# A change to a kernel

A Trainium2 kernel in raw Bass. Each change is traced through the code before it is run; then its result is given, and at the end why.

## The inputs

From the reference program:

~~~python
kernel_name = 'mk_decoder_preln_d1_seqx_r2_8773e6'
~~~

The reference program's inputs, by name, type and shape:

~~~text
x: float32 [8, 100, 512]
ctx_1024: float32 [8, 722, 512]
mask_SxS2_ik0: int32 [100, 722]
L0_attn_Wg: float32 [512, 512]
L0_attn_bg: float32 [512]
L0_attn_Wv: float32 [512, 512]
L0_attn_bv: float32 [512]
L0_attn_Wd: float32 [512, 512]
L0_attn_bd: float32 [512]
L0_xattn_Wq: float32 [512, 512]
L0_xattn_Wk: float32 [512, 512]
L0_xattn_Wv: float32 [512, 512]
L0_ffn_w_gate: float32 [2048, 512]
L0_ffn_w_up: float32 [2048, 512]
L0_ffn_w_down: float32 [512, 2048]
~~~

## The kernel

This version passes the check below. Parts that the changes do not touch are left out, as marked.

~~~python
from contextlib import ExitStack
import concourse.bass as bass
from concourse import mybir
ALU = mybir.AluOpType
ACT = mybir.ActivationFunctionType
AX = mybir.AxisListType
F32 = mybir.dt.float32
BF16 = mybir.dt.bfloat16
I16 = mybir.dt.int16
I32 = mybir.dt.int32
U8 = mybir.dt.uint8
F32R = mybir.dt.float32r
P = 128
# ... lines 14 to 16 left out
def decoder_layer(nc, x, ctx_rows, ctx_cols, mask, WgT, bg, WvT, bv, WdT, bd, Wq, Wk, WxvT,
                  w_gateT, w_upT, w_downT, out):
    B, S, D = x.shape
    T = ctx_rows.shape[1]
    I = w_gateT.shape[1]
    KD = D // P
    KI = I // P
    HB = B // 2
    NT = B - 1
    SMALL = HB - 1
    ROWS = [P] * NT
    ROWS[SMALL] = B * S - (NT - 1) * P
    GROUPS = P // ROWS[SMALL]
    START = [sum(ROWS[:t]) for t in range(NT + 1)]
# ... lines 31 to 33 left out
    TILES = [range(0, SMALL), range(SMALL, NT)]
    PAD = P - ROWS[SMALL]
    TT = (T + P - 1) // P
    TR = T - (TT - 1) * P
    TH = T // 2
    NC = I // 512
    QC = I * D // P // 2048
    SCALE = float(D) ** -0.5
    assert T % 2 == 0 and TH < 512 and max(HALF) <= 512
    ROW_PARTS = ((P, 0, 3), (P, 3, TT - 1), (TR, TT - 1, TT))
# ... lines 44 to 50 stand in the diff
        def sb(name, shape, dt):
            return ctx.enter_context(nc.sbuf_tensor(name, shape, dt))
        def sem(name):
            return ctx.enter_context(nc.semaphore(name))
        w_gate = sb("w_gate", [P, KD, I], BF16)
        w_up = sb("w_up", [P, KD, I], BF16)
        w_down = sb("w_down", [P, KI, D], BF16)
        x1 = sb("x1", [P, NT, D], F32)
        maskbias = sb("maskbias", [P, T], F32)
        ident = sb("ident", [P, P], F32)
        ident_b = sb("ident_b", [P, P], BF16)
        ones = sb("ones", [P, P], F32)
        sel = sb("sel", [P, GROUPS, P // GROUPS], F32)
# ... lines 64 to 78 left out
        am, ra, s127, fac, cf0, hm, ha, hr, hsc = (col[:, i:i + 1] for i in range(5, 14))
        sg, cf, fo = ([col[:, i:i + 1], col[:, i + 1:i + 2]] for i in (14, 16, 18))
# ... lines 81 to 110 left out
        r_raw = region(32768)
# ... lines 112 to 150 left out
        ctx_raw = [r_w.at("ctx_raw0", [P, TT, D], F32)]
        ctxT_lo = r_w.at("ctxT_lo", [P, KD, T], F32R, over=r_w.start)
        ctx_lo = [r_w.at("ctx_lo0", [P, TT, D], F32R, over=ctx_at)]
# ... lines 154 to 157 left out
        ctx_hi = r_w.at("ctx_hi", [P, TT, D], F32R)
# ... lines 159 to 173 left out
        ys = r_m.at("ys", [P, D], F32)
        yT_hi = [r_m.at(f"yT_hi{i}", [P, KD, P], F32R) for i in range(2)]
        yT_lo = [r_m.at(f"yT_lo{i}", [P, KD, P], F32R) for i in range(2)]
# ... lines 177 to 183 stand in the diff
        part = hid[:, 512:512 + D]
        hidT = r_raw.at("hidT", [P, KI, P], BF16)
        res = [r_raw.at(f"res{i}", [P, D], F32) for i in range(2)]
# ... lines 187 to 189 left out
        psS = ctx.enter_context(nc.psum_tensor("psS", [P, 2, 512], F32))
        bank = [psS[:, 0, :], psS[:, 1, :]]
        bank += [ctx.enter_context(nc.psum_tensor(f"bank{i}", [P, 512], F32))[:, :] for i in range(2, 8)]
        psT, psY = bank[6], bank[7]
        psTb, psTi = psT.bitcast(BF16), psT.bitcast(I16)
# ... lines 195 to 205 left out
        stored = [sem(f"stored{i}") for i in range(2)]
# ... lines 207 to 217 left out
        hT_ready = sem("hT_ready")
# ... lines 219 to 229 left out
        tanh_ready = sem("tanh_ready")
# ... lines 231 to 236 left out
        sel_step = sem("sel_step")
        sel_ready = sem("sel_ready")
        scan_turned = sem("scan_turned")
        x1_ready = sem("x1_ready")
# ... lines 241 to 243 left out
        wstep = sem("wstep")
# ... lines 245 to 247 left out
        q_mm = sem("q_mm")
# ... lines 249 to 251 left out
        ctxT_hi_ready = [sem(f"ctxT_hi_ready{i}") for i in range(2)]
# ... lines 253 to 258 stand in the diff
        p_ready = sem("p_ready")
        p_turned = sem("p_turned")
        PT_hi_ready = sem("PT_hi_ready")
        PT_ready = sem("PT_ready")
# ... lines 263 to 279 left out
        up_mm = sem("up_mm")
        t_ready = sem("t_ready")
        pg_ready = sem("pg_ready")
        up_copied = sem("up_copied")
        hid_ready = sem("hid_ready")
        hid_ready_p = sem("hid_ready_p")
        hq_step = sem("hq_step")
        small_step = sem("small_step")
        max_last_ready = sem("max_last_ready")
        hsc_ready = sem("hsc_ready")
        hqi_ready = sem("hqi_ready")
        hqi_ready_a = sem("hqi_ready_a")
        hid_turned = sem("hid_turned")
        hidT_ready = sem("hidT_ready")
        part_mm = sem("part_mm")
        part_ready = sem("part_ready")
        down_mm = sem("down_mm")
# ... lines 297 to 306 stand in the diff
        def raw_chunk(m, c):
# ... lines 308 to 314 left out
        def gu_bank(f, c):
            if f == NT - 1:
                return ((bank[0], bank[1]), (bank[2], bank[4]), (bank[3], bank[5]), (bank[0], bank[1]))[c]
            return bank[2 + c % 2], bank[4 + c % 2]
        def h3_bank(f):
            return bank[0] if f == NT - 1 else bank[2]
        def piece(n):
# ... lines 322 to 330 stand in the diff
            if n != SMALL:
                return t[:, :, over]
            return t.rearrange("p k (g r) -> p k g r", g=GROUPS)[:, :, :, over]
# ... lines 334 to 338 left out
        def y_parts(b):
            cut = START[b] - b * S if b > 0 else 0
            parts = []
            if b > 0:
                parts.append((b - 1, slice(ROWS[b - 1] - cut, ROWS[b - 1]), slice(0, cut)))
            if b < NT:
# ... lines 345 to 351 stand in the diff
            return t.bitcast(F32)
        block = ctx.enter_context(nc.Block())
        @block.sync
        def _(sp):
# ... lines 356 to 389 left out
            def next_cols(b, hf):
                sp.wait_ge(s_mm[hf], 1 if b == 2 else b)
                load_cols(ctxT_raw, b, hf, ctxT_in[hf])
            def next_rows(b):
# ... lines 394 to 399 stand in the diff
            for par in range(2):
                sp.sem_inc(stored[par], 16)
            sp.wait_ge(sru_mm, 6 * KD)
# ... lines 403 to 421 left out
                next_cols(b + 2, 1)
# ... lines 423 to 429 stand in the diff
            pool.memset(ident_b[:, :], 0.0).then_inc(id_zero, 1)
# ... lines 431 to 450 left out
            def cols_lo(b, hf):
                t0, t1 = TW[hf]
                pool.wait_ge(ctxT_hi_ready[hf], b - WHOLE + 1)
                pool.tensor_tensor(ctxT_lo[:, :, t0:t1], ctxT_raw[:, :, t0:t1], as_f32(ctxT_hi[:, :, t0:t1]),
# ... lines 455 to 460 stand in the diff
                                       ALU.subtract).then_inc(ctx_ready, 1)
# ... lines 462 to 496 left out
        def _(pe):
            pe.wait_ge(consts, 2)
            def mm3(dst, w_hi, w_lo, x_hi, x_lo, start, stop):
                pe.matmul(dst, w_lo, x_hi, start=start, stop=False)
# ... lines 501 to 507 stand in the diff
                    t = pe.transpose(bk[:, k * w:(k + 1) * w], hst[n % 2][0:w, cols_of(k)], ident[0:w, 0:w])
                t.then_inc(h_turned, 1)
            def m_product(k):
                pe.wait_ge(*((qk_in[k], 32) if k == 0 else (qk_ready, 2 * k)))
                for t in range(KD):
                    if k == 0:
                        mm = pe.matmul(bank[t][:, 0:D], w_q[:, k, cols_of(t)], w_k[:, k, :], start=True, stop=False)
                    else:
                        mm = mm3(bank[t][:, 0:D], qk_hi[:, k - 1, 0, cols_of(t)], w_q_lo[:, k, cols_of(t)],
# ... lines 517 to 519 left out
            def sru(j, i0=0, i1=3, k0=0, k1=KD):
                h, e = divmod(j, KD)
                for i in range(i0, i1):
# ... lines 523 to 526 left out
                    elif h == 0:
                        pe.wait_ge(w_ready_p, 3 * (e - 1) + i + 1)
                    if j < 2:
# ... lines 530 to 537 stand in the diff
                    if k1 == KD:
                        mm.then_inc(sru_mm, 1)
            def turn_scan(j):
                h, e = divmod(j, KD)
                bk = bank[6 + e % 2]
                pe.wait_ge(scan_ready, j + 1)
# ... lines 544 to 557 stand in the diff
                    if h == 0:
# ... lines 559 to 568 stand in the diff
                pe.matmul(wall[m], ones[:, :], wsum[:, m, :], start=True, stop=True).then_inc(wall_ready, 1)
            for _ in range(16):
                pe.matmul(psT[:, 0:P], ident[:, :], ident[:, :], start=True, stop=True)
# ... lines 572 to 579 left out
            pe.wait_ge(hT_ready, SMALL)
            for j in range(2 * KD - 1):
                if j == KD:
# ... lines 583 to 603 stand in the diff
            turn_rows(NT + 2)
# ... lines 605 to 612 stand in the diff
                    if b == 1:
                        pe.wait_ge(ctxT_whole_in[hf], 16)
                    elif b < WHOLE:
                        pe.wait_ge(ctxT_in[hf], 16 * (b // 2 + 1))
                    else:
# ... lines 618 to 625 stand in the diff
                    if b == 0:
                        pe.wait_ge(q_ready, k + 1)
                    if b < WHOLE:
                        mm = pe.matmul(psS[0:S, hf, 0:t1 - t0], qT[:, k, b * S:(b + 1) * S], ctxT_whole[b][:, k, t0:t1],
                                       start=(k == 0), stop=(k == KD - 1))
                    else:
                        mm = mm3(psS[0:S, hf, 0:t1 - t0], qs_hi[b % 2][:, k, :], qs_lo[b % 2][:, k, :],
# ... lines 633 to 643 left out
            def pv(b, parts=(0, 1, 2)):
                if 0 in parts:
# ... lines 646 to 648 left out
                    elif b > 1:
                        pe.wait_ge(x2_ready, b - 1)
                    if b < WHOLE:
# ... lines 652 to 659 stand in the diff
                        else:
                            mm = mm3(psY[0:S, :], PT_hi[0:r, j, :], PT_lo[0:r, j, :], ctx_hi[0:r, j, :], ctx_lo[b % 2][0:r, j, :],
# ... lines 662 to 671 left out
            def xv(t):
                n, par = P, t % 2
                pe.wait_ge(yT_ready, 2 * t + 2)
                for k in range(KD):
                    mm = mm3(psY[0:n, :], yT_hi[par][:, k, 0:n], yT_lo[par][:, k, 0:n], wx_hi[:, k, :], wx_lo[:, k, :],
                             k == 0, k == KD - 1)
                mm.then_inc(xv_mm, 1)
            def turn_q3(f, prev):
                n = ROWS[f]
                pe.wait_ge(q3_ready, f + 1)
                if prev:
                    pe.wait_ge(hidT_ready, 2 * f)
                elif f == 0:
                    pe.wait_ge(yT_ready, 3)
# ... lines 686 to 707 stand in the diff
                f, n = SMALL, ROWS[SMALL]
                pe.wait_ge(h3T_ready, f + 1)
# ... lines 710 to 716 stand in the diff
                pe.wait_ge(hqi_ready, SMALL + 1)
                for k in range(512 // P):
                    t = pe.transpose(to.bitcast(BF16)[:, cols_of(k)], hqi[:, cols_of(k)].bitcast(BF16), ident_b[:, :])
                t.then_inc(hid_turned, 2)
# ... lines 721 to 733 left out
            def turn_hid(f, half, to):
                n = ROWS[f]
                pe.wait_ge(*((hqi_ready_a, f - NT + 3) if half == 1 and f >= NT - 2 else (hqi_ready, f + 1)))
                if half == 1 and f < NT - 2:
                    pe.wait_ge(yT_ready, 2 * (f + 2) + 1)
                for i in range(KI // 2):
                    k = half * KI // 2 + i
                    t = pe.transpose(to.bitcast(BF16)[:, i * n:(i + 1) * n], hqi[0:n, cols_of(k)].bitcast(BF16), ident_b[0:n, 0:n])
                t.then_inc(hid_turned, 1)
            def down(f, to, k0=0, k1=KI):
                n = ROWS[f]
# ... lines 745 to 758 stand in the diff
                    down(f - 1, bank[5])
                scores(b + 1, 0, 0, KD - 1)
# ... lines 761 to 766 left out
                else:
                    for c in range(NC):
                        gate_up(f, c)
                pv(b)
# ... lines 771 to 790 stand in the diff
            q_rows(1, KD // 2, KD)
            pv(0)
            scores(1, 0)
            turn_y(0)
# ... lines 795 to 802 stand in the diff
            pe.wait_ge(wx_ready, 1)
# ... lines 804 to 818 stand in the diff
            turn_p(b)
            turn_hid(f - 1, 1, psT)
# ... lines 821 to 824 left out
            down(f - 1, bank[5], KI // 2, KI - 5)
            pe.wait_ge(h3T_ready, f + 1)
# ... lines 827 to 844 stand in the diff
                h = half_of(n)
                act.wait_ge(h_turned, n + 1)
                act.activation(hT_hi[h][:, :, piece(n)[2]], turned(n), ACT.Copy).then_inc(hT_hi_ready, 1)
# ... lines 848 to 870 left out
            def weight_abs(m, c):
                if c == 0:
                    act.wait_ge(raw_in[m], 16 if m != 1 else 16 * QC)
                if m == 2 and c == 0:
                    act.wait_ge(rounded, QC + 1)
                if m == 2 and c >= 2:
                    act.wait_ge(wabs, ABS_COUNT[m] - 4 + c - 1)
                act.activation(tern_chunk(m, c % 2 if m == 2 else c), raw_chunk(m, c), ACT.Abs, accum_out=wsum[:, m, c:c + 1]).then_inc(wabs, 1)
# ... lines 879 to 890 left out
            for j in range(2 * KD - 1):
# ... lines 892 to 900 left out
# ... lines 901 to 907 stand in the diff
            rows_hi(NT + 1)
# ... lines 909 to 914 stand in the diff
                act.wait_ge(s_mm[hf], b)
                act.activation(ctxT_hi[:, :, t0:t1], ctxT_raw[:, :, t0:t1], ACT.Copy).then_inc(ctxT_hi_ready[hf], 1)
# ... lines 917 to 928 left out
            def softmax(b, first=False):
                act.wait_ge(nmax_ready, b + 1)
                if not first:
                    act.wait_ge(p_turned, b)
                act.activation(pr[0:S, :], sm[0:S, :], ACT.Exp, bias=nmax, scale=SCALE, accum_out=rsum).then_inc(p_ready, 1)
# ... lines 934 to 941 left out
            def scale_y(b, first=False):
                act.wait_ge(pv_mm, b + 1)
                act.wait_ge(rinv_ready, b + 1)
                if not first:
                    act.wait_ge(y_turned, b)
                act.activation(ys[0:S, :], psY[0:S, :], ACT.Copy, scale=rinv).then_inc(ys_ready, 1)
            def y_hi(b):
                act.wait_ge(y_turned, b + 1)
                if b >= 2:
                    act.wait_ge(xv_mm, b - 1)
                for t, cols, here in y_parts(b):
                    act.activation(in_groups(yT_hi[t % 2], t, cols), for_groups(psT[:, 0:KD * S].rearrange("p (k s) -> p k s", k=KD)[:, :, here], t),
                                   ACT.Copy).then_inc(yT_hi_ready, 1)
            def tanh_gate(f, c, par, first=False):
                if c == 0:
                    act.wait_ge(sg_ready, f + 1)
                act.wait_ge(gate_mm, NC * f + c + 1)
                if not (first and c < 2):
                    act.wait_ge(pg_ready, NC * f + c - 1)
                act.activation(tt[c % 2][:, :], gu_bank(f, c)[0], ACT.Tanh, scale=sg[par]).then_inc(t_ready, NC if f == SMALL else 1)
            def copy_up(n):
                f, c = BY_POOL[n]
                if n == 0:
                    act.wait_ge(s_mm[1], B)
                act.wait_ge(up_mm, NC * f + c + 1)
                if n >= 2:
                    act.wait_ge(hid_ready_p, n - 1)
                act.activation(ups[n % 2][0:ROWS[f], :], gu_bank(f, c)[1][0:ROWS[f], :], ACT.Copy).then_inc(up_copied, 1)
            def round_second(f, src):
# ... lines 971 to 973 left out
                act.activation(hqi[0:n, I // 2:I], src[0:n, I // 2:I], ACT.Copy, scale=hsc[0:n, :]).then_inc(hqi_ready_a, 1)
            def copy_hid(f, half, at):
                act.wait_ge(hid_turned, 2 * f + half + 1)
# ... lines 977 to 985 stand in the diff
                act.activation(hidT[:, 0:512 // P, :], at.bitcast(I16)[:, 0:512].rearrange("p (k s) -> p k s", s=P),
                               ACT.Copy).then_inc(hidT_ready, 2)
            def copy_part(at):
                act.wait_ge(part_mm, 1)
# ... lines 990 to 996 stand in the diff
# ... lines 997 to 999 left out
# ... lines 1000 to 1014 stand in the diff
                    softmax(b + 1)
                    copy_hid(f, 0, bank[3])
# ... lines 1017 to 1049 left out
            y_hi(2)
            for c in range(1, NC):
# ... lines 1052 to 1058 stand in the diff
            p_hi(b)
# ... lines 1060 to 1080 stand in the diff
                rows, t, _ = piece(b)
# ... lines 1082 to 1131 left out
            def add_scan(j):
                h, e = divmod(j, KD)
                dve.wait_ge(scan_turned, j + 1)
                t0, t1 = TILES[h].start, TILES[h].stop
                if j == KD:
                    dve.wait_ge(copies_in, 16 * (GROUPS - 1))
                bk = bank[6 + e % 2][:, 0:(t1 - t0) * P].rearrange("s (t e) -> s t e", e=P)
                v = x1[:, t0:t1, cols_of(e)]
                dve.scalar_tensor_tensor(v, bk, 0.5, v, ALU.mult, ALU.add).then_inc(x1_ready, 1)
            def weight_abs(m, c):
                dve.wait_ge(raw_in[m], 16 if m != 1 else 16 * QC)
                dve.tensor_reduce(wsum[:, m, c:c + 1], raw_chunk(m, c), AX.X, ALU.add, apply_absolute_value=True).then_inc(wabs_v, 1)
# ... lines 1144 to 1189 left out
            for j in range(2 * KD - 1):
                if j == KD + 1:
# ... lines 1192 to 1202 stand in the diff
                    normalise(SMALL + 2)
                    rows_lo(SMALL + 1)
                    normalise(SMALL + 3)
                    weight_abs(0, 2)
                if j == 1:
# ... lines 1208 to 1218 stand in the diff
                        ln_stats(NT + b, b)
# ... lines 1220 to 1269 left out
            def ln3_mean(f, par):
                n, n0 = P, LN3 * f
                dve.wait_ge(x2_ready, f + 1)
                dve.bn_stats(stats[0:n, 0, :], x2[par][0:n, :]).then_inc(ln3_step, 1)
                dve.wait_ge(ln3_step, n0 + 1)
# ... lines 1275 to 1287 stand in the diff
                dve.tensor_scalar(am[0:n, :], am[0:n, :], CLIP_EPS, None, ALU.max).then_inc(ln3_step, 1)
                dve.wait_ge(ln3_step, n0 + 4)
# ... lines 1290 to 1299 left out
                dve.tensor_scalar(cf0[0:n, :], fac[0:n, :], gu_inv[0:n, 0:1], 0.5, ALU.mult, ALU.mult).then_inc(ln3_step, 1)
                dve.wait_ge(ln3_step, n0 + 8)
                dve.tensor_scalar(cf[par][0:n, :], cf0[0:n, :], fac[0:n, :], None, ALU.mult).then_inc(ln3_step, 1)
# ... lines 1303 to 1311 stand in the diff
                hc = hid[0:n, c * 512:(c + 1) * 512]
                dve.wait_ge(t_ready, NC * f + c + 1)
                dve.scalar_tensor_tensor(hc, tt[c % 2][0:n, :], 1.0, gu_bank(f, c)[0][0:n, :], ALU.add, ALU.mult).then_inc(pg_ready, 1)
# ... lines 1315 to 1333 left out
            def scale_small(f, par):
# ... lines 1335 to 1344 left out
                dve.wait_ge(hq_step, n0 + 2)
                dve.reciprocal(hr[:, :], ha[:, :]).then_inc(hq_step, 1)
                dve.wait_ge(hq_step, n0 + 3)
# ... lines 1348 to 1356 stand in the diff
                dve.wait_ge(hid_ready, NC * f + c + 1)
                dve.tensor_reduce(hm4[0:n, c:c + 1], hid[0:n, c * 512:(c + 1) * 512], AX.X, ALU.max,
                                  apply_absolute_value=True).then_inc(hq_step, 1)
            def last_gate(f, c):
                n = ROWS[f]
                dve.wait_ge(t_ready, NC * f + c + 1)
                if f == NT - 1 and c == 0:
                    dve.wait_ge(s_mm[1], B)
                dve.scalar_tensor_tensor((hid_last if f == NT - 1 else hid)[0:n, c * 512:(c + 1) * 512], tt[c % 2][0:n, :], 1.0,
                                         gu_bank(f, c)[0][0:n, :], ALU.add, ALU.mult).then_inc(pg_ready, 1)
# ... lines 1367 to 1376 left out
            def hidden_scale(f, par):
# ... lines 1378 to 1386 left out
                dve.wait_ge(hq_step, n0 + 2)
                dve.reciprocal(hr[0:n, :], ha[0:n, :]).then_inc(hq_step, 1)
# ... lines 1389 to 1394 stand in the diff
                hidden_scale(f, par)
                dve.wait_ge(hsc_ready, f + 1)
# ... lines 1397 to 1410 left out
            def result(f, at=bank[5]):
                n, par = ROWS[f], f % 2
                dve.wait_ge(down_mm, f + 1)
                dve.wait_ge(hq_step, HQ * f + (HQ - NC if f == NT - 1 else HQ))
                dve.wait_ge(stored[par], 16 * (f // 2 + 1))
                dve.scalar_tensor_tensor(res[par][0:n, :], at[0:n, :], fo[par][0:n, :], x2[par][0:n, :], ALU.mult, ALU.add).then_inc(res_ready, 1)
# ... lines 1417 to 1419 left out
            def both(b, f):
# ... lines 1421 to 1424 left out
                result(f - 1)
# ... lines 1426 to 1431 stand in the diff
                    hidden_all(f)
# ... lines 1433 to 1446 left out
            rows_lo(n + 1)
# ... lines 1448 to 1457 stand in the diff
            weight_round(1, 2)
# ... lines 1459 to 1465 left out
            dve.wait_ge(wx_hi_ready, 1)
# ... lines 1467 to 1472 stand in the diff
            softmax_max(1, 1)
# ... lines 1474 to 1495 left out
            b, f, last = B - 1, NT - 2, NT - 1
# ... lines 1497 to 1501 left out
            y_lo(b, 0)
# ... lines 1503 to 1540 stand in the diff
    from concourse import mybir as _mybir
# ... lines 1542 to 1575 left out
~~~

## The check

Each version is built for the chip and then run in the instruction-level simulator with its race detector on. The run must end, and the outputs must be finite and agree with the reference within bounds. A version can fail by a data race, a semaphore race, a deadlock, NaN or inf, wrong values, a read of memory that it has not written, or a refusal by the build. The simulator fills memory that was never written with NaN and refuses most reads of bytes that still belong to an earlier tile. The race detector takes semaphore waits and drains, with what follows from them, as order. Queue order serves between TensorE's matmuls and transposes, except in the row-tile case below; on another engine it does not order a compute instruction's write after an earlier compute instruction's read, whatever the distance. It also counts as data races, when nothing orders them, two engines on one PSUM bank and 32-partition quadrant, reads included; two matmuls from different row tiles of one tiling mode into one bank and quadrant; and two Pool instructions in which different Q7 cores both read or both write the same 16 partitions, the cores being counted from each operand's start partition. A wait on an engine's compute instruction covers its earlier compute instructions. Most reads of SBUF or PSUM bytes last written under another tensor's name are refused, padding included.

## Change 1, to the kernel above

~~~diff
--- before.py
+++ after.py
@@ -44,7 +44,6 @@
     ABS_AT = {1: [(0, 0), (0, 1)], 2: [(0, 3), (1, 0), (1, 1)], 3: [(1, 2), (1, 3)]}
     ABS_COUNT = [3, 7, 11]
     ROUND_AT = {2: [(0, 0), (0, 1)], 3: [(0, 2), (0, 3)], 4: [(1, 0)], 5: [(1, 1)]}
-    TOTAL_AT = {3: 0, 5: 1}
     WHOLE = 3
     assert QC == 4 and KD == 4 and HB == 4
     with ExitStack() as ctx:
@@ -177,7 +176,7 @@
         r_raw.back()
         x2 = [r_raw.at(f"x2{i}", [P, D], F32) for i in range(2)]
         q3i = r_raw.at("q3i", [P, D], I16)
-        h3T = r_raw.at("h3T", [P, KD, P], BF16)
+        h3T = [r_raw.at(f"h3T{i}", [P, KD, P], BF16) for i in range(2)]
         tt = [r_raw.at(f"tt{i}", [P, 512], F32) for i in range(2)]
         hid = r_raw.at("hid", [P, I], F32)
         hqi = r_raw.at("hqi", [P, I], I16)
@@ -253,6 +252,7 @@
         ctxT_ready = [sem(f"ctxT_ready{i}") for i in range(2)]
         ctx_hi_ready = sem("ctx_hi_ready")
         ctx_ready = sem("ctx_ready")
+        ctx_ready_v = sem("ctx_ready_v")
         s_mm = [sem(f"s_mm{i}") for i in range(2)]
         sm_ready = sem("sm_ready")
         nmax_ready = sem("nmax_ready")
@@ -297,10 +297,12 @@
         res_ready = sem("res_ready")
         passed = sem("passed")
         LN3 = 9
+        HID_PARTS = [0, KI // 4, KI // 2]
         HQ = NC + 4
         TW = [(0, T // 2 + T // 2 % 2), (T // 2 + T // 2 % 2, T)]
         PT_PARTS = ((0, P, 3), (3, P, TT - 4), (TT - 1, TR, 1))
-        BY_POOL = [(NT - 2, 2), (NT - 2, 3), (NT - 1, 0), (NT - 1, 1), (NT - 1, 2)]
+        BY_POOL = [(NT - 2, 0), (NT - 2, 1), (NT - 2, 2), (NT - 2, 3), (NT - 1, 0), (NT - 1, 1), (NT - 1, 2)]
+        LAST_PART = (SMALL + 2, 2)
         tern = [w_gate, w_up, w_down]
         wall = [bank[5][:, 0:QC], bank[5][:, 0:QC], psT[:, 0:QC]]
         over_down = w_down[:, :, :].rearrange("p a b -> p (a b)").bitcast(F32)
@@ -322,9 +324,11 @@
             t = n % NT
             c0 = START[t] - (CUT if t >= SMALL else 0)
             return slice(0, ROWS[t]), t, slice(c0, c0 + ROWS[t])
+        def turn_bank(n):
+            return bank[6 + (n + n // NT) % 2]
         def turned(n):
             w = ROWS[n % NT]
-            return bank[6 + n % 2][:, 0:KD * w].rearrange("p (k s) -> p k s", k=KD)
+            return turn_bank(n)[:, 0:KD * w].rearrange("p (k s) -> p k s", k=KD)
         def half_of(n):
             return int(n % NT >= SMALL)
         def in_groups(t, n, over):
@@ -345,7 +349,7 @@
                 parts.append((b, slice(0, S - cut), slice(cut, S)))
             return parts
         def p_bank(b, i):
-            return bank[2 + i] if b == 1 else bank[i]
+            return bank[2 + i] if b in (1, 2) else bank[i]
         def cols_of(e):
             return slice(e * P, (e + 1) * P)
         def as_f32(t):
@@ -394,6 +398,13 @@
                 sp.wait_ge(pv_mm, b - 1)
                 load_rows(ctx_raw[b % 2], b)
             def store(f):
+                if f == NT - 1:
+                    for half in range(2):
+                        over = slice(half * D // 2, (half + 1) * D // 2)
+                        sp.wait_ge(res_ready, f + half + 1)
+                        sp.dma_start(out.rearrange("b s d -> (b s) d")[START[f]:START[f + 1], over],
+                                     res[f % 2][0:ROWS[f], over]).then_inc(stored[f % 2], 16)
+                    return
                 sp.wait_ge(res_ready, f + 1)
                 sp.dma_start(out.rearrange("b s d -> (b s) d")[START[f]:START[f + 1], :],
                              res[f % 2][0:ROWS[f], :]).then_inc(stored[f % 2], 16)
@@ -423,7 +434,7 @@
             for f in range(B - 5, NT):
                 store(f)
             for par in range(2):
-                sp.wait_ge(stored[par], 16 * ((NT + 1 - par) // 2 + 1))
+                sp.wait_ge(stored[par], 16 * ((NT + 1 - par) // 2 + 1 + int(par == (NT - 1) % 2)))
         @block.gpsimd
         def _(pool):
             pool.memset(ident[:, :], 0.0).then_inc(id_zero, 1)
@@ -455,6 +466,8 @@
                                    ALU.subtract).then_inc(ctxT_ready[hf], 1)
             def rows_lo(b, par, parts=(0, 1, 2)):
                 for n in parts:
+                    if (b, n) == LAST_PART:
+                        continue
                     r, j0, j1 = ROW_PARTS[n]
                     pool.wait_ge(ctx_hi_ready, 3 * (b - WHOLE) + n + 1)
                     pool.tensor_tensor(ctx_lo[par][0:r, j0:j1, :], ctx_raw[par][0:r, j0:j1, :], as_f32(ctx_hi[0:r, j0:j1, :]),
@@ -501,7 +514,7 @@
                 pe.matmul(dst, w_hi, x_lo, start=False, stop=False)
                 return pe.matmul(dst, w_hi, x_hi, start=False, stop=stop)
             def turn_rows(n):
-                bk = bank[6 + n % 2]
+                bk = turn_bank(n)
                 w = ROWS[n % NT]
                 pe.wait_ge(h_ready, n + 1)
                 for k in range(KD):
@@ -530,8 +543,8 @@
                         pe.wait_ge(m_ready, min(3 * j + i + 1, KD))
                     elif k0 == 0:
                         pe.wait_ge(tanh_ready, 3 * (j - 2) + i + 1)
-                    if i == 2 and j in TOTAL_AT:
-                        pe.wait_ge(wstep, 3 * TOTAL_AT[j] + 1)
+                    if i == 2 and j in (3, 5):
+                        pe.wait_ge(wstep, 1 if j == 3 else 4)
                     for k in range(k0, k1):
                         mm = mm3(bank[3 * (j % 2) + i][:, 0:HALF[h]], w_hi[:, i, k, cols_of(e)], w_lo[:, i, k, cols_of(e)],
                                  hT_hi[h][:, k, :], hT_lo[h][:, k, :], k == 0, k == KD - 1)
@@ -544,14 +557,14 @@
                 if j < 2:
                     pe.wait_ge(hT_ready, NT - e % 2)
                 elif j >= 2 * KD - 2:
-                    pe.wait_ge(hT_ready, NT + 2 + e % 2)
+                    pe.wait_ge(hT_ready, NT + 3 - e % 2)
                 elif j >= 2:
                     pe.wait_ge(x1_ready, j - 1)
                 for i, n in enumerate(TILES[h]):
                     stop = PAD + piece(n)[2].stop
                     t = pe.transpose(bk[:, cols_of(i)], scanT[:, e, stop - P:stop], ident[:, :])
                 t.then_inc(scan_turned, 1)
-            def q_rows(h, t0, t1):
+            def q_rows(h, t0, t1, k0=0, k1=KD):
                 if t0 == 0:
                     pe.wait_ge(hT_ready, NT + TILES[h].stop)
                 for t in range(t0, t1):
@@ -559,10 +572,11 @@
                         pe.wait_ge(tanh_ready, 3 * (2 * KD - 2) + t + 1)
                     elif t == 0:
                         pe.wait_ge(q_ready, KD)
-                    for k in range(KD):
+                    for k in range(k0, k1):
                         mm = mm3(bank[2 * h + t][:, 0:HALF[h]], M_hi[:, k, cols_of(t)], M_lo[:, k, cols_of(t)],
                                  hT_hi[h][:, k, :], hT_lo[h][:, k, :], k == 0, k == KD - 1)
-                    mm.then_inc(q_mm, 1)
+                    if k1 == KD:
+                        mm.then_inc(q_mm, 1)
             def weight_total(m):
                 pe.wait_ge(wabs, ABS_COUNT[m])
                 pe.wait_ge(wabs_v, 1)
@@ -583,21 +597,27 @@
                     pe.wait_ge(hT_ready, NT)
                 sru(j, 0, 1)
                 if j == 3:
+                    sru(j, 1, 2)
+                    pe.wait_ge(tanh_ready, 3 * (j - 2) + 3)
+                    weight_total(0)
                     turn_scan(0)
                     turn_scan(1)
-                if j in TOTAL_AT:
-                    pe.wait_ge(tanh_ready, 3 * (j - 2) + 3)
-                    weight_total(TOTAL_AT[j])
-                sru(j, 1, 3)
+                    sru(j, 2, 3)
+                else:
+                    if j == 5:
+                        pe.wait_ge(tanh_ready, 3 * (j - 2) + 3)
+                        weight_total(1)
+                    sru(j, 1, 3)
                 if j == 1 or j == 2:
                     for n in (SMALL + 2 * j - 2, SMALL + 2 * j - 1):
                         pe.wait_ge(hT_ready, n - 1)
                         turn_rows(n)
                 elif j > 2:
                     turn_scan(j - 1)
-            pe.wait_ge(x1_ready, KD + 2)
+            pe.wait_ge(x1_ready, KD + 1)
             turn_rows(NT)
             sru(2 * KD - 1, 0, 1)
+            pe.wait_ge(x1_ready, KD + 2)
             turn_rows(NT + 1)
             sru(2 * KD - 1, 1, 2)
             pe.wait_ge(hT_ready, NT + 1)
@@ -605,8 +625,10 @@
             sru(2 * KD - 1, 2, 3)
             turn_scan(2 * KD - 2)
             q_rows(0, 0, 1)
+            q_rows(0, 1, 2, 0, KD // 2)
             turn_scan(2 * KD - 1)
-            q_rows(0, 1, KD)
+            q_rows(0, 1, 2, KD // 2, KD)
+            q_rows(0, 2, KD)
             def scores(b, hf, k0=0, k1=KD):
                 t0, t1 = TW[hf]
                 if k0 == 0:
@@ -618,8 +640,11 @@
                         pe.wait_ge(ctxT_ready[hf], b - WHOLE + 1)
                 if k0 == 0 and b == 2:
                     pe.wait_ge(sm_ready, 3 + hf)
-                elif k0 == 0 and hf == 0 and b > 0:
-                    pe.wait_ge(*((PT_hi_ready, 3 * b) if b <= WHOLE else (PT_ready, 3 * (b - WHOLE))))
+                elif k0 == 0 and hf == 0 and b in (1, WHOLE):
+                    if b == 1:
+                        pe.wait_ge(PT_hi_ready, 3)
+                elif k0 == 0 and hf == 0 and b > WHOLE:
+                    pe.wait_ge(PT_ready, 3 * (b - WHOLE))
                 if k0 == 0 and hf == 0 and b >= WHOLE:
                     pe.wait_ge(qs_ready, b - WHOLE + 1)
                 for k in range(k0, k1):
@@ -652,8 +677,10 @@
                         pe.wait_ge(ctx_in[b % 2], 32 * (b // 2 + 1))
                 for n in parts:
                     r, j0, j1 = ROW_PARTS[n]
-                    if b >= WHOLE:
-                        pe.wait_ge(ctx_ready, 3 * (b - WHOLE) + n + 1)
+                    if (b, n) == LAST_PART:
+                        pe.wait_ge(ctx_ready_v, 1)
+                    elif b >= WHOLE:
+                        pe.wait_ge(ctx_ready, 3 * (b - WHOLE) + n + (0 if b > LAST_PART[0] else 1))
                     for j in range(j0, j1):
                         if b < WHOLE:
                             mm = pe.matmul(psY[0:S, :], PT_whole[0:r, j, :], ctx_whole[b][0:r, j, :], start=(j == 0), stop=(j == TT - 1))
@@ -686,22 +713,27 @@
                 for k in range(KD):
                     t = pe.transpose(psTb[:, k * n:(k + 1) * n], q3i[0:n, cols_of(k)].bitcast(BF16), ident_b[0:n, 0:n])
                 t.then_inc(q3_turned, 1)
-            def gate_up(f, c):
+            def gate_up(f, c, halfway=None):
                 n, first, last = ROWS[f], f == 0, f == NT - 1
                 if first and c == 0:
                     pe.wait_ge(tern_ready, 2 * QC)
                 if c == 0:
                     pe.wait_ge(h3T_ready, f + 1)
-                if c >= 2 and not last:
+                if c >= 2 and f < NT - 2:
                     pe.wait_ge(hid_ready, NC * f + c - 1)
+                elif c >= 2 and not last:
+                    pe.wait_ge(pg_ready, NC * f + c - 1)
+                    pe.wait_ge(up_copied, c - 1)
                 if c >= 1 and last:
                     pe.wait_ge(pg_ready, NC * f + c - 2)
-                    pe.wait_ge(up_copied, c)
+                    pe.wait_ge(up_copied, c + 2)
                 for i, (w, done) in enumerate(((w_gate, gate_mm), (w_up, up_mm))):
                     if c == 1 and i == 1 and not (first or last):
                         pe.wait_ge(res_ready, f)
                     for k in range(KD):
-                        mm = pe.matmul(gu_bank(f, c)[i][0:n, :], h3T[:, k, 0:n], w[:, k, c * 512:(c + 1) * 512],
+                        if halfway is not None and i == 1 and k == KD // 2:
+                            halfway()
+                        mm = pe.matmul(gu_bank(f, c)[i][0:n, :], h3T[f % 2][:, k, 0:n], w[:, k, c * 512:(c + 1) * 512],
                                        start=(k == 0), stop=(k == KD - 1))
                     mm.then_inc(done, 1)
             def gate_up_small():
@@ -710,7 +742,7 @@
                 for i, (w, done) in enumerate(((w_gate, gate_mm), (w_up, up_mm))):
                     for k in range(KD):
                         for g in range(GROUPS):
-                            mm = pe.matmul(gu_bank(f, 0)[i][g * n:(g + 1) * n, :], h3T[:, k, 0:n], w[:, k, g * 512:(g + 1) * 512],
+                            mm = pe.matmul(gu_bank(f, 0)[i][g * n:(g + 1) * n, :], h3T[f % 2][:, k, 0:n], w[:, k, g * 512:(g + 1) * 512],
                                            start=(k == 0), stop=(k == KD - 1))
                     mm.then_inc(done, NC)
             def turn_hid_small(to):
@@ -745,14 +777,28 @@
                 if f == 0:
                     pe.wait_ge(tern_ready, 3 * QC)
                 for i in range(k0, k1):
-                    if i % (KI // 2) == 0:
+                    if f == NT - 2 and i in HID_PARTS:
+                        pe.wait_ge(hidT_ready, 2 * f + HID_PARTS.index(i) + 1)
+                    elif i % (KI // 2) == 0:
                         pe.wait_ge(hidT_ready, 2 * f + 1 + i // (KI // 2))
                     mm = pe.matmul(to[0:n, :], hidT[:, i, 0:n], w_down[:, i, :], start=(i == 0), stop=(i == KI - 1))
                 if k1 == KI:
                     mm.then_inc(down_mm, 1)
+            def down_last(to):
+                n = ROWS[NT - 1]
+                for half in range(2):
+                    over = slice(half * D // 2, (half + 1) * D // 2)
+                    for i in range(KI):
+                        if half == 0 and i in HID_PARTS:
+                            pe.wait_ge(hidT_ready, 2 * (NT - 2) + 3 + HID_PARTS.index(i) + 1)
+                        mm = pe.matmul(to[0:n, over], hidT[:, i, 0:n], w_down[:, i, over], start=(i == 0), stop=(i == KI - 1))
+                    mm.then_inc(down_mm, 1)
             def both(b, f):
                 turn_p(b)
+                if b == WHOLE:
+                    turn_hid(f - 1, 0, bank[3])
                 if f - 1 == SMALL:
+                    turn_hid_small(bank[3])
                     down_small(bank[5])
                 else:
                     turn_hid(f - 1, 1, psT)
@@ -771,20 +817,22 @@
                 scores(b + 1, 1, 0, KD // 2)
                 turn_y(b)
                 scores(b + 1, 1, KD // 2, KD)
-                if f == SMALL:
-                    turn_hid_small(bank[3])
-                else:
+                if f != SMALL:
                     turn_hid(f, 0, bank[3])
                 xv(b - 1)
+            n = NT + SMALL
             scores(0, 0, 0, KD - 1)
-            for n in (NT + SMALL, NT + SMALL + 1):
-                pe.wait_ge(x1_ready, 2 * KD)
-                turn_rows(n)
+            pe.wait_ge(x1_ready, 2 * KD)
+            turn_rows(n)
             scores(0, 0, KD - 1, KD)
-            for n in (NT + SMALL + 2, NT + SMALL + 3):
-                pe.wait_ge(hT_ready, n - 1)
-                turn_rows(n)
-            scores(0, 1)
+            turn_rows(n + 1)
+            scores(0, 1, 0, 1)
+            pe.wait_ge(hT_ready, n + 1)
+            turn_rows(n + 2)
+            scores(0, 1, 1, 2)
+            pe.wait_ge(hT_ready, n + 2)
+            turn_rows(n + 3)
+            scores(0, 1, 2, KD)
             q_rows(1, 0, KD // 2)
             weight_total(2)
             turn_p(0)
@@ -795,8 +843,9 @@
             scores(1, 1)
             scores(2, 0)
             turn_p(1)
+            scores(2, 1, 0, 1)
             pv(1)
-            scores(2, 1, 0, KD // 2)
+            scores(2, 1, 1, KD // 2)
             pe.wait_ge(yT_ready, 1)
             turn_y(1)
             scores(2, 1, KD // 2, KD)
@@ -804,15 +853,15 @@
             xv(0)
             turn_p(2)
             scores(3, 0)
-            pv(2)
+            pv(2, (0, 1))
             turn_q3(0, False)
+            pv(2, (2,))
             gate_up(0, 0)
             turn_y(2)
             for c in range(1, NC):
                 gate_up(0, c)
             scores(3, 1)
             xv(1)
-            turn_hid(0, 0, bank[3])
             for b in range(3, B - 1):
                 both(b, b - 2)
             b, f, last = B - 1, NT - 2, NT - 1
@@ -827,18 +876,19 @@
             turn_y(b)
             down(f - 1, bank[5], KI - 5, KI)
             xv(last)
-            for c in range(NC):
+            for c in range(NC - 1):
                 gate_up(f, c)
-            turn_q3(last, False)
+            gate_up(f, NC - 1, lambda: turn_q3(last, False))
             for c in range(NC):
                 gate_up(last, c)
-            pe.wait_ge(pg_ready, NC * last + 2)
-            turn_hid(f, 0, bank[2])
+            turn_hid(f, 0, psY)
             turn_hid(f, 1, psT)
-            down(f, psY)
+            pe.wait_ge(up_copied, 6)
+            down(f, bank[4])
             turn_hid(last, 0, bank[3])
             turn_hid(last, 1, psT)
-            down(last, bank[5])
+            pe.wait_ge(up_copied, 7)
+            down_last(bank[5])
         @block.scalar
         def _(act):
             def rows_hi(n):
@@ -901,7 +951,6 @@
                 if j == 2 * KD - 2:
                     rows_hi(NT)
                     weight_abs(2, 0)
-                    weight_abs(2, 1)
                 for m, c in ABS_AT.get(j, ()):
                     weight_abs(m, c)
             sru_tanh(2 * KD - 1, 0, 1)
@@ -909,6 +958,7 @@
             sru_tanh(2 * KD - 1, 1, 2)
             rows_hi(NT + 2)
             sru_tanh(2 * KD - 1, 2, 3)
+            weight_abs(2, 1)
             def cols_hi(b, hf):
                 t0, t1 = TW[hf]
                 act.wait_ge(ctxT_in[hf], 16 * b)
@@ -977,9 +1027,16 @@
                 n = ROWS[f]
                 if half == 0 and f > 0:
                     act.wait_ge(down_mm, f)
-                act.activation(hidT[:, half * KI // 2:(half + 1) * KI // 2, 0:n],
-                               at.bitcast(I16)[:, 0:KI // 2 * n].rearrange("p (k s) -> p k s", s=n),
-                               ACT.Copy).then_inc(hidT_ready, 1)
+                k0, pieces = half * KI // 2, 2 if f >= NT - 2 and half == 0 else 1
+                w = KI // 2 // pieces
+                for i in range(pieces):
+                    act.activation(hidT[:, k0 + i * w:k0 + (i + 1) * w, 0:n],
+                                   at.bitcast(I16)[:, i * w * n:(i + 1) * w * n].rearrange("p (k s) -> p k s", s=n),
+                                   ACT.Copy).then_inc(hidT_ready, 1)
+            def round_small():
+                act.wait_ge(hsc_ready, SMALL + 1)
+                act.wait_ge(hid_turned, 2 * SMALL)
+                act.activation(hqi[:, 0:512], hid[:, 0:512], ACT.Copy, scale=hsc).then_inc(hqi_ready, 1)
             def copy_hid_small(at):
                 act.wait_ge(hid_turned, 2 * SMALL + 2)
                 act.wait_ge(down_mm, SMALL)
@@ -990,7 +1047,10 @@
                 act.activation(part, at, ACT.Copy).then_inc(part_ready, 1)
             def both(b, f):
                 p_hi(b)
+                if b == WHOLE:
+                    copy_hid(f - 1, 0, bank[3])
                 if f - 1 == SMALL:
+                    copy_hid_small(bank[3])
                     copy_part(bank[5])
                 else:
                     copy_hid(f - 1, 1, psT)
@@ -1000,15 +1060,19 @@
                 cols_hi(b + 1, 1)
                 for c in range(1 if f == SMALL else NC):
                     tanh_gate(f, c, f % 2)
+                if f == SMALL:
+                    scale_y(b)
+                    round_small()
+                    y_hi(b)
+                    cols_hi(b + 2, 0)
+                    softmax(b + 1)
+                    return
                 if b < B - 2:
                     cols_hi(b + 2, 0)
                 scale_y(b)
                 y_hi(b)
                 if b < B - 2:
-                    if f == SMALL:
-                        copy_hid_small(bank[3])
-                    else:
-                        copy_hid(f, 0, bank[3])
+                    copy_hid(f, 0, bank[3])
                     softmax(b + 1)
                 else:
                     ctx_rows_hi(b + 1, (0,))
@@ -1052,7 +1116,6 @@
                 tanh_gate(0, c, 0, first=True)
             cols_hi(4, 0)
             softmax(3)
-            copy_hid(0, 0, bank[3])
             for b in range(3, B - 1):
                 both(b, b - 2)
             b, f, last = B - 1, NT - 2, NT - 1
@@ -1060,21 +1123,18 @@
             copy_hid(f - 1, 1, psT)
             scale_y(b)
             y_hi(b)
-            tanh_gate(f, 0, f % 2)
-            tanh_gate(f, 1, f % 2)
-            for c in range(2, NC):
+            for c in range(NC):
                 tanh_gate(f, c, f % 2)
-                copy_up(c - 2)
+                copy_up(c)
             for c in range(NC):
                 tanh_gate(last, c, last % 2)
                 if c < NC - 1:
-                    copy_up(c + 2)
+                    copy_up(NC + c)
             round_second(f, hid)
-            copy_hid(f, 0, bank[2])
+            copy_hid(f, 0, psY)
             copy_hid(f, 1, psT)
             round_second(last, hid_last)
             copy_hid(last, 0, bank[3])
-            copy_hid(last, 1, psT)
         @block.vector
         def _(dve):
             def ln_stats(n, b):
@@ -1192,11 +1252,10 @@
                     dve.wait_ge(rstd_ready, 3)
                     normalise(NT)
                 if j == 2 * KD - 2:
-                    add_scan(j - 1)
                     rows_lo(NT)
                     normalise(NT + 2)
-                if j + 1 in TOTAL_AT:
-                    weight_scale(TOTAL_AT[j + 1])
+                if j == 4:
+                    weight_scale(1)
                 sru_scan(j)
                 if j == 0:
                     rows_lo(SMALL)
@@ -1208,11 +1267,13 @@
                     rows_lo(SMALL + 2)
                     rows_lo(SMALL + 3)
                 if j == 2:
+                    weight_scale(0)
                     add_scan(0)
                 if 2 <= j < 2 * KD - 2:
                     add_scan(j - 1)
                 if j == KD + 1:
                     normalise(NT + 1)
+                    add_scan(j)
                 if j == KD:
                     dve.wait_ge(x1_ready, KD)
                     for b in TILES[0]:
@@ -1275,13 +1336,19 @@
                 dve.sem_inc(passed, 1)
                 dve.bn_aggr(mv[0:n, 0, :], stats[0:n, 0, :]).then_inc(mv3_ready, 1)
             def ln3_quant(f, par):
+                ln3_norm(f, par)
+                ln3_round(f, par)
+            def ln3_norm(f, par):
                 n, n0 = P, LN3 * f
                 h3 = h3_bank(f)
                 if f == 0:
-                    dve.wait_ge(PT_hi_ready, 6)
+                    dve.wait_ge(PT_hi_ready, 9)
                 dve.wait_ge(rstd3_ready, f + 1)
                 dve.tensor_scalar(h3[0:n, :], x2[par][0:n, :], mv[0:n, 0, 0:1], rstd[0:n, 0:1],
                                   ALU.subtract, ALU.mult).then_inc(ln3_step, 1)
+            def ln3_round(f, par):
+                n, n0 = P, LN3 * f
+                h3 = h3_bank(f)
                 dve.wait_ge(ln3_step, n0 + 2)
                 dve.tensor_reduce(am[0:n, :], h3[0:n, :], AX.X, ALU.max, apply_absolute_value=True).then_inc(ln3_step, 1)
                 dve.wait_ge(ln3_step, n0 + 3)
@@ -1303,9 +1370,9 @@
             def copy_q3(f):
                 n = ROWS[f]
                 dve.wait_ge(q3_turned, f + 1)
-                if f > 0:
-                    dve.wait_ge(up_mm, NC * f)
-                dve.tensor_scalar(h3T[:, :, 0:n], psTi[:, 0:KD * n].rearrange("p (k s) -> p k s", k=KD), 127.0, -128.0,
+                if f > 1:
+                    dve.wait_ge(up_mm, NC * (f - 1))
+                dve.tensor_scalar(h3T[f % 2][:, :, 0:n], psTi[:, 0:KD * n].rearrange("p (k s) -> p k s", k=KD), 127.0, -128.0,
                                   ALU.min, ALU.max).then_inc(h3T_ready, 1)
             def hidden(f, c, maxima=True):
                 n = ROWS[f]
@@ -1348,9 +1415,6 @@
                 dve.tensor_scalar(hsc[:, :], hr[:, :], cf[par], 127.0, ALU.mult, ALU.mult).then_inc(hsc_ready, 1)
             def quant_small(f, par):
                 scale_small(f, par)
-                dve.wait_ge(hsc_ready, f + 1)
-                dve.wait_ge(hid_turned, 2 * f)
-                dve.tensor_scalar(hqi[:, 0:512], hid[:, 0:512], hsc[:, :], None, ALU.mult).then_inc(hqi_ready, 1)
                 down_scale(f, par)
             def hidden_max(f, c):
                 n = ROWS[f]
@@ -1389,6 +1453,8 @@
                 dve.wait_ge(hq_step, n0 + 3)
                 if last:
                     dve.wait_ge(hqi_ready_a, 1)
+                if f == SMALL + 1:
+                    dve.wait_ge(hqi_ready, f)
                 dve.tensor_scalar(hsc[0:n, :], hr[0:n, :], cf[par][0:n, :], 127.0, ALU.mult, ALU.mult).then_inc(hsc_ready, 1)
             def round_hidden(f, par):
                 n = ROWS[f]
@@ -1426,6 +1492,10 @@
                 softmax_max(b + 1, 0)
                 softmax_inv(b)
                 if f == SMALL:
+                    r, j0, j1 = ROW_PARTS[LAST_PART[1]]
+                    dve.wait_ge(ctx_hi_ready, 3 * (b - WHOLE) + 3)
+                    dve.tensor_tensor(ctx_lo[b % 2][0:r, j0:j1, :], ctx_raw[b % 2][0:r, j0:j1, :], as_f32(ctx_hi[0:r, j0:j1, :]),
+                                      ALU.subtract).then_inc(ctx_ready_v, 1)
                     hidden_small(f)
                     quant_small(f, f % 2)
                 else:
@@ -1448,10 +1518,6 @@
             normalise(n + 3)
             rows_lo(n + 2)
             rows_lo(n + 3)
-            dve.tensor_reduce(sel[:, 0, :], ident[:, :].rearrange("p (g r) -> p r g", g=GROUPS), AX.X, ALU.add).then_inc(sel_step, 1)
-            dve.wait_ge(sel_step, 1)
-            dve.tensor_scalar(sel[:, 1:GROUPS, :], sel[:, 0:1, :].to_broadcast([P, GROUPS - 1, P // GROUPS]), 1.0, None,
-                              ALU.mult).then_inc(sel_ready, 1)
             dve.wait_ge(mask_ready, 1)
             softmax_max(0, 0, first=True)
             softmax_max(0, 1, first=True)
@@ -1467,6 +1533,10 @@
             dve.tensor_tensor(wx_lo[:, :, :], wx_raw[:, :, :], as_f32(wx_hi[:, :, :]), ALU.subtract).then_inc(wx_ready, 1)
             dve.wait_ge(wstep, 9)
             dve.tensor_tensor(gu_inv[:, :], winv[:, 0:1], winv[:, 1:2], ALU.mult).then_inc(wstep, 1)
+            dve.tensor_reduce(sel[:, 0, :], ident[:, :].rearrange("p (g r) -> p r g", g=GROUPS), AX.X, ALU.add).then_inc(sel_step, 1)
+            dve.wait_ge(sel_step, 1)
+            dve.tensor_scalar(sel[:, 1:GROUPS, :], sel[:, 0:1, :].to_broadcast([P, GROUPS - 1, P // GROUPS]), 1.0, None,
+                              ALU.mult).then_inc(sel_ready, 1)
             dve.wait_ge(wstep, 10)
             softmax_max(1, 0)
             y_lo(0, 0)
@@ -1503,38 +1573,49 @@
             result(f - 1)
             dve.wait_ge(res_ready, f)
             ln3_stats(last, last % 2)
-            hidden(f, 0)
-            hidden(f, 1, maxima=False)
-            ln3_quant(last, last % 2)
+            last_gate(f, 0)
+            ln3_norm(last, last % 2)
+            last_gate(f, 1)
+            ln3_round(last, last % 2)
             copy_q3(last)
-            hidden_max(f, 0)
             last_gate(f, 2)
-            hidden_max(f, 1)
+            last_max(0)
             last_gate(f, 3)
+            last_max(1)
             last_gate(last, 0)
-            last_max(0)
-            last_max(1)
-            last_gate(last, 1)
+            last_max(2)
+            last_max(3)
             hidden_scale(f, f % 2)
-            last_max(2)
-            last_gate(last, 2)
             round_first(f, hid)
             down_scale(f, f % 2)
+            last_gate(last, 1)
+            last_gate(last, 2)
+            last_max(4)
             last_gate(last, 3)
-            last_max(3)
+            last_max(5)
             c, n = NC - 1, ROWS[last]
             hc = hid_last[0:n, c * 512:(c + 1) * 512]
             dve.wait_ge(pg_ready, NC * last + c + 1)
             dve.wait_ge(up_mm, NC * last + c + 1)
             dve.tensor_tensor(hc, hc, gu_bank(last, c)[1][0:n, :], ALU.mult).then_inc(hid_ready, 1)
-            last_max(4)
-            dve.wait_ge(hid_ready, NC * f + 3)
+            last_max(6)
+            dve.wait_ge(hid_ready, NC * f + 1)
             dve.tensor_reduce(hm4_last[0:n, c:c + 1], hc, AX.X, ALU.max, apply_absolute_value=True).then_inc(max_last_ready, 1)
             hidden_scale(last, last % 2)
             round_first(last, hid_last)
             down_scale(last, last % 2)
-            result(f, psY)
-            result(last)
+            result(f, bank[4])
+            dve.wait_ge(hid_turned, 2 * last + 2)
+            dve.wait_ge(down_mm, last)
+            dve.tensor_scalar(hidT[:, KI // 2:KI, 0:n], psTi[:, 0:KI // 2 * n].rearrange("p (k s) -> p k s", s=n), 1.0, None,
+                              ALU.mult).then_inc(hidT_ready, 1)
+            dve.wait_ge(hq_step, HQ * last + HQ - NC)
+            dve.wait_ge(stored[last % 2], 16 * (last // 2 + 1))
+            for half in range(2):
+                over = slice(half * D // 2, (half + 1) * D // 2)
+                dve.wait_ge(down_mm, last + half + 1)
+                dve.scalar_tensor_tensor(res[last % 2][0:n, over], bank[5][0:n, over], fo[last % 2][0:n, :],
+                                         x2[last % 2][0:n, over], ALU.mult, ALU.add).then_inc(res_ready, 1)
 def kernel(**inputs):
     import numpy as _np
     import concourse.bacc as _bacc
~~~

### Trace

1. The hunks, in the diff's order.
- `TOTAL_AT` goes. `h3T` becomes a pair of 1024-byte tiles in `r_raw`. `ctx_ready_v`, `HID_PARTS` and `LAST_PART` are new, and `BY_POOL` grows to seven.
- `turn_bank` changes the row-turn banks 6/7, and `p_bank` moves b=2 to banks 2 and up.
- The sync queue stores the last tile in two column halves.
- Pool skips context part (5,2).
- PE: `weight_total(0)`, `turn_scan` and `q_rows` are interleaved differently. `scores` loses a wait, and `pv` and `gate_up` get new waits. Small-tile turns move to the next `both`. `down_last` writes bank 5 in two halves.
- ACT: `round_small`, split `copy_hid`, and seven `copy_up` calls.
- DVE: part (5,2), split `ln3_quant`, later `sel`, a new tail order, the last `hidT` half, and a two-half final result.

2. Sizes. `KD == 4` gives D=512, and `HB == 4` with the tile counts fits B=8, NT=7, SMALL=3. `hid[:, 0:512]` for four groups fits NC=4, so I=2048, KI=16 and `ROWS[SMALL]`=32. The last tile is f=6 with 128 rows, since only `ROWS[3]` differs from P.

3. `turn_bank`. Rows 0–6 keep their banks. Rows 7..13 use 6,7,6,7,6,7,6. Does row 7 meet the scans? Bank 6 was last used by `turn_scan(4)`, whose reader gives `x1_ready` 5 = `KD + 1`. Row 8 on bank 7 waits 6. `turn_scan(6)` on bank 6 waits `hT_ready` 10, covering row 9. `turn_scan(7)` on bank 7 waits 9, covering row 8. Row 10 on bank 7 waits `x1_ready` 8, and rows 12 and 13 wait `hT_ready` 11 and 12. These agree.

4. `weight_total(0)` writes bank 5 after `tanh_ready` 6, so the j=1, i=2 reader is done. `sru(3, 2, 3)` overwrites bank 5 only after `wstep` 1. DVE calls `weight_scale(0)` at j=2. PE reaches the total without a later DVE scan, because the three `wabs` come from ACT at j=1 and j=2. No cycle shows. `q_rows(0, 1, 2, 0, KD // 2)` leaves bank 1 open across a scan turn in bank 7, which is a different bank.

5. Scores and P. `scores(3, 0)` has lost its wait. Who read psS for b=2? `turn_p(2)`, earlier on PE, waits for the exponent of b=2, which follows the DVE reads of both halves. P(2) now lies in banks from 2, so bank 0 is clear. `ln3_norm(0)` writes bank 2 only after `PT_hi_ready` 9, which covers P(2). The DVE and ACT order around that wait is left out.

6. Context part (5,2). Pool's `ctx_ready` stands at 6 after b=4 and 8 after b=5. `pv(5)` waits 7, 8 and then `ctx_ready_v` 1. `pv(6)` waits 9, 10, 11 and `pv(7)` starts at 12. The DVE subtract waits `ctx_hi_ready` 9. It stands before `hidden_small`, so `pv(5)` does not wait on `hidden_small`.

7. `round_small`. Does later DVE work overwrite its operands? `hsc` is rewritten at f=4 after `hqi_ready` 4, the increment of `round_small` itself. `hid` is rewritten after a `t_ready` that ACT raises later than `round_small`. The transposes of tile 2 are covered by `hid_turned` 6. The order of `hqi_ready` increments is kept: ACT waits on `hsc_ready` 4, and DVE waits on `hqi_ready` 4 before its fifth.

8. `h3T`. `copy_q3(f)` waits `up_mm` 4(f-1), the end of gate/up for f-2, the previous user of the same slot. The visible `r_raw` tiles from `x2` to `res` grow from 30720 to 31744 bytes against 32768. Lines 187–189 are left out, so the total is not complete.

9. Tail gate/up. `gate_up(5, 2)` reuses banks 2 and 4 after `pg_ready` 21 and `up_copied` 1. `gate_up(6, 1)` waits 23 and 3, c=2 waits 24 and 4, and c=3 waits 25 and 5. Each names the previous users of its banks. `copy_up(2)` waits `hid_ready_p` 1, which the Pool product of (5,0) can give. `hid_ready` is 20 after tile 4 and the one remaining DVE product makes 21, as `NC * f + 1` asks.

10. Tail hidden turns. `turn_hid(5, 0, psY)` follows the x2 read of psY through `h3T_ready` 7. `down(5, bank[4])` waits `up_copied` 6, the reader of (6,1) up in bank 4. `hidT_ready` reaches 10 after tile 4. Tile 5 gives 11, 12, 13 and tile 6 gives 14, 15, 16, the last by DVE. `down_last` waits exactly 14, 15, 16. Bank 5 is entered after `up_copied` 7, so its copy is done.

11. `down_last(bank[5])`, by hand. Half 0 runs i=0..15 into `to[0:n, over]` with columns 0:256 and then raises `down_mm` from 6 to 7. Half 1 runs i=0..15 into columns 256:512 of the same `to`, with no wait before or inside it, because the waits sit under `half == 0`. It then raises `down_mm` to 8.
The second `start=True` clears the whole bank's written-bits, as the Trainium skill's "PSUM — Partial Sum Buffer" page states. The first group is finished and its data stay, so the values are not harmed by that.

12. The reader. DVE runs `dve.wait_ge(down_mm, last + half + 1)`, so half 0 needs 7, and then reads `bank[5][0:n, over]`, columns 0:256 on partitions 0–127. Can something hold PE's second half back until this read ends? PE waits on nothing after `hidT_ready` 16. Can something hold DVE back until 8? The `hidT_ready` copy, `hq_step` 52 and `stored` waits all stand before the loop and none follows from half 1. `down_mm` 7 is only half 0. So the read of bank 5 and sixteen writes into bank 5 are unordered.

13. Do disjoint columns save it? `bank[5]` is one `[P, 512]` F32 tensor: 512 × 4 = 2048 bytes, one bank. The same PSUM page says two engines in one bank and quadrant collide even at disjoint columns, and that bank × quadrant must be guarded by semaphore. All four quadrants are shared here. The check counts this as a data race.

14. The sync side. `store(6)` waits `res_ready` 7 and 8 and writes disjoint columns. `stored[0]` gets the initial 16, tiles 0, 2, 4 and two halves: 96 = 16 × 6. The closing wait is 16 × (8 // 2 + 1 + 1) = 96. This agrees.

15. Weighing. The counts of the moved work close where they are printed, and the hidden lines leave only small doubts about space and about the order near `ln3_norm(0)`. The bank 5 fault needs no unseen line and is present on every schedule, since no edge orders DVE's half-0 read against PE's half-1 matmuls. It should be met as a PSUM bank conflict between TensorE and VectorE at the end of the kernel.

Verdict before the run: it fails with a data race (chance of passing: 4 in 100).

### Result

The version failed with a semaphore race.

~~~text
SemaphoreRace: PE (I-2037) waits for semaphore $214 hidT_ready >= 14, which can be met by Activation (I-2555) (incremented it to 14) and also by DVE (I-3522) (incremented it to 16): on hardware the wait may pass after either.
~~~

## Trying a fix

PE (I-2037) is `down_last` at i=0, waiting for `hidT_ready` 14. ACT's `copy_hid(last, 0, bank[3])` raises 14 and 15, while DVE's new copy of `hidT[:, KI // 2:KI, 0:n]` is meant to raise 16. That copy waits only for `hid_turned` 14 and `down_mm` 6, so its increment is ordered after neither PE's wait nor ACT's increments. It may supply 14 or 15 before ACT's piece exists. The DVE `then_inc(hidT_ready, 1)` set this off. A repair must stop it counting for ACT's pieces; its own semaphore does so and keeps both copies free to overlap, unlike a DVE wait for 15. The PSUM conflict of steps 11 to 13 is independent and stays: half 1 needs another bank, and `psY` is free by then.

~~~diff
--- before.py
+++ after.py
@@ -292,4 +292,5 @@
         hid_turned = sem("hid_turned")
         hidT_ready = sem("hidT_ready")
+        hidT_ready_v = sem("hidT_ready_v")
         part_mm = sem("part_mm")
         part_ready = sem("part_ready")
@@ -791,6 +792,6 @@
                     for i in range(KI):
                         if half == 0 and i in HID_PARTS:
-                            pe.wait_ge(hidT_ready, 2 * (NT - 2) + 3 + HID_PARTS.index(i) + 1)
-                        mm = pe.matmul(to[0:n, over], hidT[:, i, 0:n], w_down[:, i, over], start=(i == 0), stop=(i == KI - 1))
+                            pe.wait_ge(*((hidT_ready_v, 1) if i == KI // 2 else (hidT_ready, 2 * (NT - 2) + 3 + HID_PARTS.index(i) + 1)))
+                        mm = pe.matmul(to[half][0:n, over], hidT[:, i, 0:n], w_down[:, i, over], start=(i == 0), stop=(i == KI - 1))
                     mm.then_inc(down_mm, 1)
             def both(b, f):
@@ -889,5 +890,5 @@
             turn_hid(last, 1, psT)
             pe.wait_ge(up_copied, 7)
-            down_last(bank[5])
+            down_last((bank[5], psY))
         @block.scalar
         def _(act):
@@ -1609,5 +1610,5 @@
             dve.wait_ge(down_mm, last)
             dve.tensor_scalar(hidT[:, KI // 2:KI, 0:n], psTi[:, 0:KI // 2 * n].rearrange("p (k s) -> p k s", s=n), 1.0, None,
-                              ALU.mult).then_inc(hidT_ready, 1)
+                              ALU.mult).then_inc(hidT_ready_v, 1)
             dve.wait_ge(hq_step, HQ * last + HQ - NC)
             dve.wait_ge(stored[last % 2], 16 * (last // 2 + 1))
@@ -1615,5 +1616,5 @@
                 over = slice(half * D // 2, (half + 1) * D // 2)
                 dve.wait_ge(down_mm, last + half + 1)
-                dve.scalar_tensor_tensor(res[last % 2][0:n, over], bank[5][0:n, over], fo[last % 2][0:n, :],
+                dve.scalar_tensor_tensor(res[last % 2][0:n, over], (bank[5], psY)[half][0:n, over], fo[last % 2][0:n, :],
                                          x2[last % 2][0:n, over], ALU.mult, ALU.add).then_inc(res_ready, 1)
 def kernel(**inputs):
~~~

`hidT_ready` now has ACT alone and ends at 15; `hidT_ready_v` 1 guards i=8. PE's half 1 goes to `psY`, whose last reader, ACT's copy of tile 5, is covered by `hidT_ready` 12, so DVE's read of bank 5 has no writer beside it. One semaphore is added, which should fit. The remaining risk is a fault in left-out lines or in the reordered middle that the first stop hid. Chance of passing: 77 in 100.

The patched version passed the check.

The pass confirms both mends together: the count of `hidT_ready` no longer mixes engines, and the halves of `down_last` no longer share a bank. Neither hunk was tested alone, and the patched version was not run on a chip. The patch cures the fault. It adds no wait and keeps the copies on two engines and the result in two halves; it costs one semaphore and takes `psY` for half 1.

## Why change 1 failed

A wait for at least a count is safe from an increment that it did not count when that increment is ordered after the wait, or after the increments that the wait counted. DVE's increment was ordered after neither PE's wait for 14 nor ACT's increment to 14, and that is the race in the message. Before the change `copy_hid(last, 1, psT)` made the last increment on ACT, behind half 0 in the same queue, so the count could not run ahead of the data.

A second fault stood behind it. The check counts two engines on one PSUM bank and quadrant as a race, and the Trainium skill's page "PSUM — Partial Sum Buffer" says disjoint columns do not help. Before the change `result(last)` read bank 5 only after the one complete group.

A chip would be exposed too: the Trainium skill's page "Trainium Architecture — The Big Picture" says that engines synchronise only through semaphores, so tile 5's old values in `hidT` could be read. How often that happens is not run.

The trace in hindsight. Step 10 went wrong: "tile 6 gives 14, 15, 16, the last by DVE. `down_last` waits exactly 14, 15, 16." It matched totals and assumed that DVE's increment comes last. ACT's half-0 copy and the DVE copy both wait for PE events, and nothing ranks the two copies. Step 15's claim that the counts close fell with it. The counts of steps 8, 12 and 14 recheck: 31744 bytes, `hq_step` 52 and `stored` 96.

Steps 11 to 13 named a second fault: DVE reading columns 0:256 of bank 5 while PE writes 256:512. By the printed check and the PSUM page it is real, but the run stopped on the semaphore, so no run reported it. Step 15 and the verdict were thus wrong to expect this conflict to be what the run reports. The patched version does not have it: half 1 goes to `psY`.

To carry over. When part of a copy moves to a second engine but keeps the shared semaphore, check, for each wait that does not mean to count its increment, that the increment is ordered after that wait or after the increments that the wait counts. Matching totals do not show this.
